# A change to a kernel

A Trainium2 kernel in raw Bass. Each change is traced through the code before it is run; then its result is given, and at the end why.

## The kernel

This version passes the check below. Parts that the changes do not touch are left out, as marked.

~~~python
from collections import namedtuple
from contextlib import ExitStack
import concourse.bass as bass
from concourse import mybir
F32 = mybir.dt.float32
F32R = mybir.dt.float32r
BF16 = mybir.dt.bfloat16
I32 = mybir.dt.int32
U32 = mybir.dt.uint32
ALU = mybir.AluOpType
ACT = mybir.ActivationFunctionType
AX = mybir.AxisListType
P = 128
HEADS = 16
EPS = 1e-5
def due(n):
    return not isinstance(n, int) or n > 0
def at(step, i, count, first=0):
    if first <= i < count:
        step(i)
def build(nc, x, ctx_in, wqT, bq, wkT, bk, wvT, bv, woT, bo, gateT, ebias, w1, w2, w3, out):
    B, S, D = x.shape
    K = ctx_in.shape[1]
    DH = D // HEADS
    E, _, HID = w1.shape
    T = B * S
    SCALE = float(DH) ** -0.5
    QUADS, PAIRS, HALVES = B // 4, B // 2, 2 * B
    HC = (HID + P - 1) // P
    CHUNK = [min(P, HID - c * P) for c in range(HC)]
    EARLY = QUADS * 3 // 4
    PART = EARLY, QUADS - EARLY
    T_OF = [4 * S * n for n in PART]
    CAP = [n + P for n in T_OF]
    NT_OF = [2 * n // P + E - 1 for n in T_OF]
    NT, NT0 = sum(NT_OF), NT_OF[0]
    assert NT0 <= P
    SPARE = (E - 1) * P
    ROW = D + 1
    NOWHERE = 4 * T
    VW = 32
    B_Q = HEADS
    assert S == P and D == P and HEADS == 16 and DH == 8 and B % 4 == 0
    xs_dram = [nc.dram_tensor(f"expert_rows{i}", [E * n + SPARE, ROW], F32, kind="Internal").ap()
               for i, n in enumerate(CAP)]
    qk_dram = nc.dram_tensor("head_rows", [2, P, 4 * P + 4 * K], F32, kind="Internal").ap()
    nm_dram = nc.dram_tensor("maxima", [2, 2 * B_Q * P], F32, kind="Internal").ap()
    y_dram = [nc.dram_tensor(f"expert_results{i}", [2 * n, D], F32, kind="Internal").ap()
              for i, n in enumerate(T_OF)]
    table_dram = nc.dram_tensor("tile_table", [2, 2, P], I32, kind="Internal").ap()
    with ExitStack() as stack:
        def sb(name, shape, dt=F32):
            return stack.enter_context(nc.sbuf_tensor(name, shape, dt))
        def ps(name, shape, dt=F32):
            return stack.enter_context(nc.psum_tensor(name, shape, dt))
        names = iter(range(10 ** 6))
        def sem(name):
            return stack.enter_context(nc.semaphore(name))
# ... lines 59 to 67 left out
        before = sb("before", [P, P], BF16)
# ... lines 69 to 71 left out
        place_of = sb("place_of", [P, B, 2], I32)
        padding = sb("padding", [P, ROW])
        x_s, c_s = sb("x_s", [P, 3, 2 * D]), sb("c_s", [P, 3, 2 * D])
        x2 = sb("x2", [P, B, D])
# ... lines 76 to 82 left out
        QH, QL, KH, KL = slice(0, 2 * P), slice(2 * P, 4 * P), slice(4 * P, 4 * P + 2 * K), slice(4 * P + 2 * K, 4 * P + 4 * K)
# ... lines 84 to 88 left out
        rden, on, onT = sb("rden", [P, 16, 2]), sb("on", [P, 2, D]), sb("onT", [P, 2 * P])
        xn2, xn2T = sb("xn2", [P, 2, 4, D]), sb("xn2T", [P, 4 * P])
        lmax, ex, esum, rsum = sb("lmax", [P, 4]), sb("ex", [P, 4, E]), sb("esum", [P, 4]), sb("rsum", [P, 4])
        prb, biased = sb("prb", [P, 4, E]), sb("biased", [P, 4, E])
        top, topi = sb("top", [P, 4, 8]), sb("topi", [P, 4, 8], U32)
        chosen = sb("chosen", [P, 2, 5, 2, E], BF16)
        gate_w, gates = sb("gate_w", [P, 4, 2, E]), sb("gates", [P, 2, 4, 2])
        row_of = sb("row_of", [P, 2, 5, E])
        place_w, places = sb("place_w", [P, 4, 2, E]), sb("places", [P, 2, 4, 2], I32)
        rows = sb("rows", [P, 2, 2, ROW])
        second_row = sb("second_row", [P, E])
        region_less = sb("region_less", [P, 2, E])
        upto_e = sb("upto_e", [P, E, E])
        cnt, ntile, jump = sb("cnt", [P, E], I32), sb("ntile", [P, E], I32), sb("jump", [P, E])
        part, upto = sb("part", [P, E, E]), sb("upto", [P, E])
        tvec, passed, skip = sb("tvec", [P, 1]), sb("passed", [P, 1]), sb("skip", [P, 1])
        passes, skips = sb("passes", [P, E]), sb("skips", [P, E])
        tile_col = sb("tile_col", [P, 2, 2], I32)
        ends = sb("ends", [1, 2, E], I32)
        t_exp, t_row = sb("t_exp", [1, 8 + (NT + 3) // 4 * 4], I32), sb("t_row", [1, NT], I32)
        NX = 12
        old_q = qs[:, :, :, :, :, :].rearrange("p r s e b q -> p r (s e b q)").bitcast(F32)
        xs = old_q[:, 2, 0:NX * ROW].rearrange("p (q r) -> p q r", q=NX)
        xsT_h, xsT_l = (qk[:, n, 0:4 * P].rearrange("p (q t) -> p q t", q=4) for n in range(2))
        free = 0
# ... lines 114 to 120 left out
        LG, YB = 4, 4
        both = old_q[:, 0:2, :].rearrange("p r n -> p (r n)").rearrange("p (y g k d) -> p y g k d", y=YB, g=LG, k=2)
        score_b, turned_b = ps("score_b", [P, 2, 512]), ps("turned_b", [P, 2, 512])
        u_b, m_a, m_b, m_c = (ps(n, [P, 512]) for n in ("u_b", "m_a", "m_b", "m_c"))
        h1_b, h3_b = (score_b[:, 0, :], score_b[:, 1, :]), (turned_b[:, 0, :], turned_b[:, 1, :])
        hT_b, y_b = m_a, u_b
        def xT_b(t):
            return score_b[:, 1, t * P:t * P + P] if t < 2 else turned_b[:, 1, 0:P] if t == 2 else m_c[:, 0:P]
        weights, ffn_weights, consts = sem("weights"), sem("ffn_weights"), sem("consts")
        late_weights, cleared_q, cleared_v = sem("late_weights"), sem("cleared_q"), sem("cleared_v")
        ready, bo_p, bo_ready = (sem(n) for n in ("ready", "bo_p", "bo_ready"))
        spare_r, linked = sem("spare_r"), sem("linked")
        weights_h, weights_l = sem("weights_h"), sem("weights_l")
        piece_in = [sem(f"piece_in{n}") for n in range(2)]
        ATTENTION = ("stats1 var1 eps1 mean1 rstd1 shift1 xn xbo T T_e qk qh ql kh kl v v_e S max mT nm_e ST exp PV "
                     "U back rden on onT onT_e O x2 stats2 var2 eps2 mean2 rstd2 shift2 xn2 xn2T xn2T_e logits "
                     "lmax lsub ex esum rsum prb biased top topi chosen gate_w gates pos row_of place_w places "
                     "rows placed").split()
        c = namedtuple("Attention", ATTENTION)(*[sem("a_" + n) for n in ATTENTION])
        x_in, c_in = [sem(f"x_in{n}") for n in range(3)], [sem(f"c_in{n}") for n in range(3)]
        qk_out, nm_out, nm_in = sem("qk_out"), sem("nm_out"), sem("nm_in")
        stacked_q, stacked_k = sem("stacked_q"), sem("stacked_k")
        scat = [sem(f"scat{n}") for n in range(2)]
        table, ended, padded, pad_rows = sem("table"), sem("ended"), sem("padded"), sem("pad_rows")
        counted, table_out = sem("counted"), sem("table_out")
        EXPERTS = "xT xT_h xT_l h act hid hT hT_e y y_e".split()
        f = namedtuple("Experts", EXPERTS)(*[sem("f_" + n) for n in EXPERTS])
        tile_in = [sem(f"tile_in{n}") for n in range(NX)]
        tile_out = [sem(f"tile_out{n}") for n in range(4)]
        y_in = [sem(f"y_in{n}") for n in range(YB)]
        added, total, stored = sem("added"), sem("total"), [sem(f"stored{n}") for n in range(YB)]
        block = stack.enter_context(nc.Block())
        N_WEIGHTS, N_LATE, N_CONSTS, N_READY = 7, 5, 18, 3
        PIECES = 2 * E
        STACK_Q, STACK_K = 16 * 6, 16 * 3
        def piece(n):
            e = n // 2
            cols = slice(e * HID, e * HID + HID)
            return (w1, w1_h[:, cols], w1_l[:, cols], e) if n % 2 == 0 else (w3, w3_h[:, cols], w3_l[:, cols], e)
        def tile(step, t):
            if 0 <= t < NT:
                step(t, t % 4)
        def three_passes(eng, out, lhs, rhs, **where):
            (lh, ll), (rh, rl) = lhs, rhs
            eng.matmul(out, lh, rh, start=True, stop=False, **where)
            eng.matmul(out, lh, rl, start=False, stop=False, **where)
            return eng.matmul(out, ll, rh, start=False, stop=True, **where)
        def settled(eng):
            eng.nop(nofuse=True)
        @block.sync
        def _(eng):
            def load_x(p):
                if due(2 * p - 4): eng.wait_ge(c.xn, 2 * p - 4)
                if due(p - 2): eng.wait_ge(c.xbo, p - 2)
                eng.dma_start(x_s[:, p % 3, :].rearrange("p (b d) -> p b d", b=2),
                              x[2 * p:2 * p + 2, :, :].rearrange("b s d -> s b d")).then_inc(x_in[p % 3], 16)
            def load_c(p):
                if due(p - 2): eng.wait_ge(c.T, p - 2)
                eng.dma_start(c_s[0:K, p % 3, :].rearrange("p (b d) -> p b d", b=2),
                              ctx_in[2 * p:2 * p + 2, :, :].rearrange("b k d -> k b d")).then_inc(c_in[p % 3], 16)
            def write_rows(p):
                eng.wait_ge(c.ql, p + 1)
                eng.wait_ge(c.kl, p + 1)
                if due(p - 1):
                    eng.wait_ge(stacked_q, STACK_Q * (p - 1))
                    eng.wait_ge(stacked_k, STACK_K * (p - 1))
                eng.dma_start(qk_dram[p % 2], qk[:, p % 2, :].bitcast(F32)).then_inc(qk_out, 16)
            def stack_q(p):
                eng.wait_ge(qk_out, 16 * (p + 1))
                if due(4 * p - 8): eng.wait_ge(c.ST, 4 * p - 8)
                eng.wait_ge(cleared_q, min(p + 1, 3))
                parts = qk_dram[p % 2].rearrange("(s x e) c -> e x s c", x=16, e=2)
                for t, cols in enumerate((QH, QL, QH)):
                    for e in range(2):
                        eng.dma_start(qs[4 * e + t:P:8, p % 3, :, e, :, :].rearrange("p s b q -> p s (b q)").bitcast(F32),
                                      parts[e, :, :, cols]).then_inc(stacked_q, 16)
            def stack_k(p):
                eng.wait_ge(qk_out, 16 * (p + 1))
                eng.wait_ge(consts, N_CONSTS)
                if due(4 * p - 8): eng.wait_ge(c.ST, 4 * p - 8)
                parts = qk_dram[p % 2].rearrange("(s x) c -> x s c", x=32)
                for t, cols in enumerate((KH, KH, KL)):
                    eng.dma_start(ks[t:P:4, p % 3, :, :].bitcast(F32), parts[:, :, cols]).then_inc(stacked_k, 16)
            def write_maxima(p):
                eng.wait_ge(c.nm_e, p + 1)
                if due(p - 1): eng.wait_ge(nm_in, 16 * (p - 1))
                eng.dma_start(nm_dram[p % 2].rearrange("(h q) -> h q", q=P), nm_s[:, p % 2, :].bitcast(F32)
                              ).then_inc(nm_out, 16)
            def stack_maxima(p):
                eng.wait_ge(nm_out, 16 * (p + 1))
                if due(4 * p - 8): eng.wait_ge(c.ST, 4 * p - 8)
                eng.dma_start(qs[63:P:64, p % 3, :, :, :, :].rearrange("p s e b q -> p (s e b q)").bitcast(F32),
                              nm_dram[p % 2].rearrange("(a n) -> a n", a=2)).then_inc(nm_in, 16)
            def load_piece(n):
                whole, _, _, e = piece(n)
                if due(n - 1): eng.wait_ge(weights_l, n - 1)
                eng.dma_start(w_in[:, n % 2, :], whole[e, :, :]).then_inc(piece_in[n % 2], 16)
# ... lines 218 to 228 left out
            for dst, src in ((bo_b, bo), (eb_b, ebias)):
                n = src.shape[0]
                eng.dma_start(dst[:, :], src.rearrange("(a n) -> a n", a=1).broadcast_to((P, n))).then_inc(late_weights, 16)
            def later(n):
                if 2 <= n < 2 + HC:
# ... lines 234 to 237 left out
                if 5 <= n < 5 + E - 1:
                    if n == 5:
                        eng.wait_ge(pad_rows, 2)
                    for i in range(2):
                        r = E * CAP[i] + (n - 5) * P
                        eng.dma_start(xs_dram[i][r:r + P, :], padding[:, :]).then_inc(spare_r, 16)
            for n in range(-6, QUADS + 6):
                at(write_rows, 2 * n + 6, PAIRS)
# ... lines 246 to 261 left out
            def pad_ends(i):
                eng.wait_ge(ended, i + 1)
                eng.load(end_rows, ends[0:1, i, :])
                for reg in end_rows:
                    row = bass.RuntimeValue.of_register_unchecked(reg).with_bounds(min_val=0, max_val=E * CAP[i] - P)
                    eng.dma_start(xs_dram[i][bass.ds(row, P), :], padding[:, :]).then_inc(padded, 16)
            def write_table(i):
                n, first = NT_OF[i], NT0 * i
                eng.wait_ge(counted, 2 * (i + 1))
                eng.wait_ge(linked, 1)
                for k in range(2):
                    eng.dma_start(table_dram[i, k].rearrange("(p a) -> p a", a=1), tile_col[:, i, k:k + 1]
                                  ).then_inc(table_out, 16)
                eng.wait_ge(table_out, 32 * (i + 1))
                for k, dst in enumerate((t_row[0:1, first:first + n], t_exp[0:1, 4 + first:4 + first + n])):
                    eng.dma_start(dst, table_dram[i, k:k + 1, 0:n]).then_inc(table, 16)
            def tiles_ready(i):
                for h in range(2):
                    eng.wait_ge(scat[h], 16 * 4 * sum(PART[:i + 1]))
                eng.wait_ge(padded, 16 * E * (i + 1))
                eng.wait_ge(spare_r, 16 * 2 * (E - 1))
                eng.wait_ge(table, 32 * (i + 1))
            def tile_load(t, q):
                i = t >= NT0
                if t == 0: eng.wait_ge(c.ST, HALVES - 8)
                if due(t - NX + 1):
                    eng.wait_ge(f.xT, t - NX + 1)
                    eng.wait_ge(tile_out[q], ((t - NX) // 4 + 1) * 16)
                row = eng.value_load(t_row[0:1, t:t + 1], min_val=0, max_val=E * CAP[i] + SPARE - P)
                eng.dma_start(xs[:, t % NX, :], xs_dram[i][bass.ds(row, P), :]).then_inc(tile_in[t % NX], 16)
            def results_there(i):
                for q in range(4):
                    eng.wait_ge(tile_out[q], 16 * ((sum(NT_OF[:i + 1]) - q + 3) // 4))
            def y_load(n):
                q, i = n % YB, n >= EARLY
                if n < YB: eng.wait_ge(c.ST, HALVES)
                if due(n - YB + 1): eng.wait_ge(total, n - YB + 1)
                first = (n - EARLY * i) * LG
                src = y_dram[i].rearrange("(p b k) d -> p b k d", p=P, k=2)[:, first:first + LG, :, :]
                eng.dma_start(both[:, q, :, :, :], src).then_inc(y_in[q], 16)
            pad_ends(0)
# ... lines 303 to 321 left out
        def _(eng):
            made = [0]
            def const(ins):
                ins.then_inc(consts, 1)
                made[0] += 1
                eng.wait_ge(consts, made[0])
# ... lines 328 to 352 left out
            eng.memset(padding[:, 0:D], 0.0).then_inc(pad_rows, 1)
            eng.memset(padding[:, D:ROW].bitcast(I32), NOWHERE).then_inc(pad_rows, 1)
            def clear_values(p):
                part = v1[:, p * 2 * HEADS * VW:(p + 1) * 2 * HEADS * VW]
                eng.memset(part, 0.0).then_inc(cleared_v, 1)
                eng.wait_ge(cleared_v, 2 * p + 1)
                settled(eng)
                eng.memset(part.rearrange("p (n w) -> p n w", w=VW)[:, :, DH:DH + 1], 1.0).then_inc(cleared_v, 1)
            def rstd(m, var, used, eps, mean, rstd_, shift, mv, ve, mn, rs, sh):
                def run(n):
                    h = n % 2
                    eng.wait_ge(var, m * n + m)
                    if due(m * n - m): eng.wait_ge(used, m * n - m)
                    settled(eng)
                    eng.tensor_scalar(ve[:, h, :], mv[:, h, :, 1], EPS, None, ALU.add).then_inc(eps, 1)
                    eng.tensor_scalar(mn[:, h, :], mv[:, h, :, 0], -1.0, None, ALU.mult).then_inc(mean, 1)
                    eng.wait_ge(eps, n + 1)
                    eng.tensor_tensor(rs[:, h, :], ve[:, h, :], minus_half[:, :].broadcast_to((P, m)),
                                      ALU.pow).then_inc(rstd_, 1)
                    eng.wait_ge(rstd_, n + 1)
                    eng.wait_ge(mean, n + 1)
                    settled(eng)
                    eng.tensor_tensor(sh[:, h, :], mn[:, h, :], rs[:, h, :], ALU.mult).then_inc(shift, 1)
                return run
            def keep_input(p):
                if p == 0:
                    eng.wait_ge(bo_ready, 1)
                eng.wait_ge(x_in[p % 3], 16 * (p // 3 + 1))
                settled(eng)
                eng.tensor_tensor(x2[:, 2 * p:2 * p + 2, :], x_s[:, p % 3, :].rearrange("p (b d) -> p b d", b=2),
                                  bo_sum[:, :].unsqueeze(1).broadcast_to((P, 2, D)), ALU.add).then_inc(c.xbo, 1)
            def gated_rows(b):
                n, u, h = b // 4, b % 4, b % 2
                eng.wait_ge(c.gates, n + 1)
                eng.wait_ge(c.xn2, b + 1)
                if due(b - h): eng.wait_ge(scat[h], 16 * (b - h))
                settled(eng)
                eng.tensor_tensor(rows[:, h, :, 0:D], xn2[:, n % 2, u:u + 1, :].broadcast_to((P, 2, D)),
                                  gates[:, n % 2, u, :].unsqueeze(2).broadcast_to((P, 2, D)), ALU.mult).then_inc(c.rows, 1)
                eng.tensor_copy(rows[:, h, :, D:ROW].bitcast(I32),
                                place_of[:, b:b + 1, :].rearrange("p a k -> p k a")).then_inc(c.placed, 1)
            def send(b, k):
                n, u, h = b // 4, b % 4, b % 2
                if k == 0:
                    eng.wait_ge(c.places, n + 1)
                    eng.wait_ge(c.rows, b + 1)
                    eng.wait_ge(c.placed, b + 1)
                    settled(eng)
                eng.indirect_dma_start(
                    xs_dram[n >= EARLY], bass.IndirectOffsetOnAxis(ap=places[:, n % 2, u, k:k + 1], axis=0),
                    rows[:, h, k, :], None).then_inc(scat[h], 16)
            def scatter(b):
                gated_rows(b)
                send(b, 0)
                send(b, 1)
            rstd1 = rstd(2, c.var1, c.xn, c.eps1, c.mean1, c.rstd1, c.shift1, mv1, ve1, mn1, rs1, sh1)
            rstd2 = rstd(4, c.var2, c.xn2, c.eps2, c.mean2, c.rstd2, c.shift2, mv2, ve2, mn2, rs2, sh2)
            for n in range(-6, QUADS - 2):
                at(keep_input, 2 * n + 9, PAIRS)
                at(keep_input, 2 * n + 10, PAIRS)
                at(rstd1, 2 * n + 10, PAIRS)
                at(clear_values, 2 * n + 10, 4)
                at(scatter, 4 * n - 4, B)
                at(scatter, 4 * n - 3, B)
                at(scatter, 4 * n - 2, B)
                at(scatter, 4 * n - 1, B)
                at(rstd2, n + 1, QUADS)
                at(rstd1, 2 * n + 11, PAIRS)
                at(clear_values, 2 * n + 11, 4)
            def results(t, q):
                i = t >= NT0
                eng.wait_ge(f.y_e, t + 1)
                if t < NX: eng.wait_ge(tile_in[t], 16)
                settled(eng)
                where = xs[:, t % NX, D:ROW].bitcast(I32)
                eng.indirect_dma_start(
                    y_dram[i], bass.IndirectOffsetOnAxis(ap=where, axis=0), y_s[:, q, :], None,
                    bounds_check=2 * T_OF[i] - 1, oob_is_err=False).then_inc(tile_out[q], 16)
            def part_of_sending(n):
                b, part = divmod(n, 3)
                if part == 0:
                    gated_rows(b)
                else:
                    send(b, part - 1)
            for r in range(-2, NT + 2):
                tile(results, r - 2)
                if r == 5:
                    rstd2(QUADS - 1)
                for n, first in ((QUADS - 3, -2), (QUADS - 2, 22), (QUADS - 1, 46)):
                    if r in range(first, first + 24, 2):
                        part_of_sending(12 * n + (r - first) // 2)
        @block.vector
        def _(eng):
            def clear_queries(p):
                eng.memset(qs[:, p, :, :, :, :].bitcast(F32), 0.0).then_inc(cleared_q, 1)
            clear_queries(0)
            eng.wait_ge(weights, 16 * N_WEIGHTS)
            for dst, src in ((wq_p, wq_s), (wk_p, wk_s)):
                eng.tensor_scalar(dst[:, :].rearrange("p (h d e) -> p h e d", e=2, d=DH),
                                  src[:, :].rearrange("p (h e d) -> p h e d", e=2, d=DH),
                                  SCALE if src is wq_s else 1.0, None, ALU.mult).then_inc(ready, 1)
            eng.tensor_scalar(bqs_s[:, :], bq_s[:, :], SCALE, None, ALU.mult).then_inc(ready, 1)
            eng.wait_ge(bo_p, 1)
            eng.tensor_tensor(bo_sum[:, :], bo_b[:, :], m_c[:, 0:D], ALU.add).then_inc(bo_ready, 1)
            def stats1(b):
                p, u = b // 2, b % 2
                eng.wait_ge(x_in[p % 3], 16 * (p // 3 + 1))
                if due(b - 3): eng.wait_ge(c.var1, b - 3)
                settled(eng)
                eng.bn_stats(st1[:, b % 4, :], x_s[:, p % 3, u * D:u * D + D]).then_inc(c.stats1, 1)
            def var1(b):
                p, u = b // 2, b % 2
                eng.wait_ge(c.stats1, b + 1)
                if due(p - 1): eng.wait_ge(c.shift1, p - 1)
                settled(eng)
                eng.bn_aggr(mv1[:, p % 2, u, :], st1[:, b % 4, :]).then_inc(c.var1, 1)
            def low_q(p):
                eng.wait_ge(c.qh, p + 1)
                eng.wait_ge(c.kh, p + 1)
                if due(p - 1): eng.wait_ge(qk_out, 16 * (p - 1))
                eng.scalar_tensor_tensor(out=qk[:, p % 2, QL], in0=m_a[:, 0:2 * P], scalar=bqs_s[:, 0:1],
                                         in1=qk[:, p % 2, QH], op0=ALU.add, op1=ALU.subtract).then_inc(c.ql, 1)
            def low_k(p):
                eng.wait_ge(c.qh, p + 1)
                eng.wait_ge(c.kh, p + 1)
                if due(p - 1): eng.wait_ge(qk_out, 16 * (p - 1))
                eng.scalar_tensor_tensor(out=qk[:, p % 2, KL], in0=m_a[:, 2 * P:2 * P + 2 * K], scalar=bk_s[:, 0:1],
                                         in1=qk[:, p % 2, KH], op0=ALU.add, op1=ALU.subtract).then_inc(c.kl, 1)
            def maxima(g):
                p, u, h = g // 4, g // 2 % 2, g % 2
                eng.wait_ge(c.S, g + 1)
                if due(p - 1): eng.wait_ge(c.mT, p - 1)
                eng.tensor_reduce(nm[:, p % 2, :].rearrange("p (a h n u) -> p a h n u", a=2, h=2, u=2)[:, :, h, :, u],
                                  score_b[:, :, 0:4 * K].rearrange("p a (n k) -> p a n k", k=K),
                                  AX.X, ALU.max, negate=True).then_inc(c.max, 1)
            o_all = m_b[:, :].rearrange("p (t w) -> p t w", w=VW)
            def denominators(m):
                eng.wait_ge(c.back, m + 1)
                if due(m): eng.wait_ge(c.on, m)
                eng.reciprocal(rden[:, :, :], o_all[:, :, DH:2 * DH + 2:DH + 1]).then_inc(c.rden, 1)
            def divide(m):
                eng.wait_ge(c.rden, m + 1)
                if due(m): eng.wait_ge(c.onT, m)
                eng.tensor_tensor(on[:, :, :].rearrange("p b (t j d) -> p (b t) j d", j=2, d=DH),
                                  o_all[:, :, 0:2 * DH + 2].rearrange("p t (j e) -> p t j e", j=2)[:, :, :, 0:DH],
                                  rden[:, :, :].unsqueeze(3).broadcast_to((P, 16, 2, DH)), ALU.mult).then_inc(c.on, 1)
            def residual(m):
                eng.wait_ge(c.O, m + 1)
                eng.wait_ge(c.xbo, m + 1)
                two = x2[:, 2 * m:2 * m + 2, :].rearrange("p b d -> p (b d)")
                eng.tensor_tensor(two, m_c[:, 0:2 * D], two, ALU.add).then_inc(c.x2, 1)
            def stats2(b):
                eng.wait_ge(c.x2, b // 2 + 1)
                if due(b - 3): eng.wait_ge(c.var2, b - 3)
                settled(eng)
                eng.bn_stats(st2[:, b % 4, :], x2[:, b, :]).then_inc(c.stats2, 1)
            def var2(b):
                n, u = b // 4, b % 4
                eng.wait_ge(c.stats2, b + 1)
                if due(n - 1): eng.wait_ge(c.shift2, n - 1)
                settled(eng)
                eng.bn_aggr(mv2[:, n % 2, u, :], st2[:, u, :]).then_inc(c.var2, 1)
            logit = m_b[:, 0:4 * E].rearrange("p (b e) -> p b e", e=E)
            def over_e(a):
                return a.unsqueeze(2).broadcast_to((P, 4, E))
            def logit_max(n):
                eng.wait_ge(c.logits, n + 1)
                if due(n): eng.wait_ge(c.lsub, n)
                eng.tensor_reduce(lmax[:, :], logit, AX.X, ALU.max).then_inc(c.lmax, 1)
            def logit_shift(n):
                eng.wait_ge(c.lmax, n + 1)
                if due(n): eng.wait_ge(c.prb, n)
                eng.tensor_tensor(ex[:, :, :], logit, over_e(lmax[:, :]), ALU.subtract).then_inc(c.lsub, 1)
            def ex_sum(n):
                eng.wait_ge(c.ex, n + 1)
                if due(n): eng.wait_ge(c.rsum, n)
                eng.tensor_reduce(esum[:, :], ex[:, :, :], AX.X, ALU.add).then_inc(c.esum, 1)
            def share(n):
                eng.wait_ge(c.esum, n + 1)
                if due(n): eng.wait_ge(c.prb, n)
                eng.reciprocal(rsum[:, :], esum[:, :]).then_inc(c.rsum, 1)
            def probabilities(n):
                eng.wait_ge(c.rsum, n + 1)
                if due(n): eng.wait_ge(c.gate_w, n)
                eng.tensor_tensor(prb[:, :, :], ex[:, :, :], over_e(rsum[:, :]), ALU.mult).then_inc(c.prb, 1)
            def bias(n):
                eng.wait_ge(c.prb, n + 1)
                if due(n): eng.wait_ge(c.topi, 4 * n)
                eng.tensor_tensor(biased[:, :, :], prb[:, :, :], eb_b[:, :].unsqueeze(1).broadcast_to((P, 4, E)),
                                  ALU.add).then_inc(c.biased, 1)
            def best(b):
                eng.wait_ge(c.biased, b // 4 + 1)
                if due(b - 3): eng.wait_ge(c.topi, b - 3)
                settled(eng)
                eng.max(top[:, b % 4, :], biased[:, b % 4, :]).then_inc(c.top, 1)
            def best_index(b):
                eng.wait_ge(c.top, b + 1)
                if due(b // 4): eng.wait_ge(c.chosen, b // 4)
                settled(eng)
                eng.max_index(topi[:, b % 4, :], top[:, b % 4, :], biased[:, b % 4, :]).then_inc(c.topi, 1)
            def one_hot(n):
                eng.wait_ge(c.topi, 4 * n + 4)
                if due(n - 1): eng.wait_ge(c.pos, n - 1)
                if due(n - 1): eng.wait_ge(c.place_w, n - 1)
                eng.tensor_tensor(
                    chosen[:, n % 2, 0:4, :, :],
                    iota_e[:, :].unsqueeze(1).unsqueeze(1).broadcast_to((P, 4, 2, E)),
                    topi[:, :, 0:2].unsqueeze(3).broadcast_to((P, 4, 2, E)), ALU.is_equal).then_inc(c.chosen, 1)
            def gate_parts(n):
                eng.wait_ge(c.chosen, n + 1)
                if due(n): eng.wait_ge(c.gates, n)
                eng.tensor_tensor(gate_w[:, :, :, :], chosen[:, n % 2, 0:4, :, :],
                                  prb[:, :, :].unsqueeze(2).broadcast_to((P, 4, 2, E)), ALU.mult).then_inc(c.gate_w, 1)
            def gate_sums(n):
                eng.wait_ge(c.gate_w, n + 1)
                if due(4 * n - 4): eng.wait_ge(c.rows, 4 * n - 4)
                eng.tensor_reduce(gates[:, n % 2, :, :], gate_w[:, :, :, :], AX.X, ALU.add).then_inc(c.gates, 1)
            def rank(n):
                h = n % 2
                eng.wait_ge(c.pos, n + 1)
                if due(n): eng.wait_ge(c.row_of, n)
                if due(n - 1): eng.wait_ge(c.place_w, n - 1)
                eng.tensor_tensor(
                    row_of[:, h, :, :], m_b[:, 4 * E:9 * E].rearrange("p (b e) -> p b e", e=E),
                    (second_row[:, :] if n == EARLY else row_of[:, 1 - h, 4, :]).unsqueeze(1).broadcast_to((P, 5, E)),
                    ALU.add).then_inc(c.row_of, 1)
            def place_parts(n):
                h = n % 2
                eng.wait_ge(c.row_of, n + 1)
                if due(n): eng.wait_ge(c.places, n)
                eng.tensor_tensor(place_w[:, :, :, :], chosen[:, h, 0:4, :, :],
                                  row_of[:, h, 0:4, :].unsqueeze(2).broadcast_to((P, 4, 2, E)),
                                  ALU.mult).then_inc(c.place_w, 1)
            def place_sums(n):
                eng.wait_ge(c.place_w, n + 1)
                for h in range(2):
                    if due(n - 1): eng.wait_ge(scat[h], 64 * (n - 1))
                with nc.allow_low_precision(reason="row numbers are whole and below 2**24"):
                    eng.tensor_reduce(places[:, n % 2, :, :], place_w[:, :, :, :], AX.X, ALU.add).then_inc(c.places, 1)
            def low_part(n):
                _, high, low, _ = piece(n)
                eng.wait_ge(weights_h, n + 1)
                eng.tensor_tensor(low, w_in[:, n % 2, :], high, ALU.subtract).then_inc(weights_l, 1)
            made = [0]
            def link(ins):
                ins.then_inc(linked, 1)
                made[0] += 1
                eng.wait_ge(linked, made[0])
            def sums(out, parts):
                link(eng.tensor_reduce(out, parts, AX.X, ALU.add))
            def tile_counts(i):
                last = sum(PART[:i + 1])
                eng.wait_ge(c.row_of, last)
                final = row_of[:, (last - 1) % 2, 4, :]
                eng.tensor_copy(ends[:, i, :], final[0:1, :]).then_inc(ended, 1)
                link(eng.tensor_tensor(cnt[:, :], final, region_less[:, i, :], ALU.subtract))
                link(eng.tensor_scalar(ntile[:, :], cnt[:, :], P.bit_length() - 1, None, ALU.logical_shift_right))
                link(eng.tensor_scalar(jump[:, :], ntile[:, :], -float(P), float(CAP[i]), ALU.mult, ALU.add))
                link(eng.tensor_tensor(part[:, :, :], upto_e[:, :, :],
                                       ntile[:, :].unsqueeze(1).broadcast_to((P, E, E)), ALU.mult))
                sums(upto[:, :], part[:, :, :])
            def tile_rows(i):
                link(eng.tensor_tensor(passes[:, :], tvec[:, :].broadcast_to((P, E)), upto[:, :], ALU.is_ge))
                link(eng.tensor_tensor(skips[:, :], passes[:, :], jump[:, :], ALU.mult))
                sums(skip[:, :], skips[:, :])
                sums(passed[:, :], passes[:, :])
                eng.scalar_tensor_tensor(out=tile_col[:, i, 0:1], in0=tvec[:, :], scalar=float(P),
                                         in1=skip[:, :], op0=ALU.mult, op1=ALU.add).then_inc(counted, 1)
                eng.tensor_scalar(tile_col[:, i, 1:2], passed[:, :], float(E - 1), None, ALU.min).then_inc(counted, 1)
            link(eng.memset(t_exp[:, :], 0))
            for n in range(-6, QUADS - 1):
# ... lines 624 to 683 left out
            def gated(t, q):
                h = q % 2
                eng.wait_ge(f.act, t + 1)
                if due(t - 1): eng.wait_ge(f.hT, t - 1)
                eng.tensor_tensor(hid[:, h, :], h3_b[h][:, 0:HID], act[:, h, :], ALU.mult).then_inc(f.hid, 1)
            def hidden(t, q):
                h = q % 2
                eng.wait_ge(f.hT, t + 1)
                if due(t - 1): eng.wait_ge(f.y, t - 1)
                eng.tensor_copy(hidT[:, h, :, :],
                                hT_b[:, 0:HC * P].rearrange("p (c t) -> p c t", c=HC)).then_inc(f.hT_e, 1)
            def tokens_low(t, q):
                eng.wait_ge(f.xT_h, max(t + 1, 2))
                if t == 0: eng.wait_ge(qk_out, 16 * PAIRS)
                if due(t - 3): eng.wait_ge(f.h, t - 3)
                eng.tensor_tensor(xsT_l[:, q, :], xT_b(t), xsT_h[:, q, :], ALU.subtract).then_inc(f.xT_l, 1)
            def add_up(n):
                q, whole = n % YB, x2[:, n * LG:n * LG + LG, :]
                eng.wait_ge(y_in[q], (n - q) * 4 + 16)
                eng.tensor_tensor(whole, whole, both[:, q, :, 0, :], ALU.add).then_inc(added, 1)
                eng.wait_ge(added, n + 1)
                eng.tensor_tensor(whole, whole, both[:, q, :, 1, :], ALU.add).then_inc(total, 1)
            def place(n):
                rank(n)
                place_parts(n)
                gate_sums(n)
                place_sums(n)
# ... lines 711 to 792 left out
        def _(eng):
            eng.wait_ge(ready, N_READY)
            def normalise1(b):
                p, u = b // 2, b % 2
                eng.wait_ge(c.shift1, p + 1)
                if due(p - 1): eng.wait_ge(c.T, p - 1)
                eng.activation(xn[:, b % 4, :], x_s[:, p % 3, u * D:u * D + D], ACT.Identity,
                               bias=sh1[:, p % 2, u:u + 1], scale=rs1[:, p % 2, u:u + 1]).then_inc(c.xn, 1)
            def inputs(p):
                eng.wait_ge(c.T, p + 1)
                if due(p): eng.wait_ge(c.v, p)
                eng.activation(xcT[:, :], m_a[:, 0:2 * P + 2 * K], ACT.Copy).then_inc(c.T_e, 1)
            def high_q(p):
                eng.wait_ge(c.qk, p + 1)
                if due(p - 1): eng.wait_ge(qk_out, 16 * (p - 1))
                eng.activation(qk[:, p % 2, QH], m_a[:, 0:2 * P], ACT.Identity, bias=bqs_s[:, 0:1]).then_inc(c.qh, 1)
            def high_k(p):
                eng.wait_ge(c.qk, p + 1)
                if due(p - 1): eng.wait_ge(qk_out, 16 * (p - 1))
                eng.activation(qk[:, p % 2, KH], m_a[:, 2 * P:2 * P + 2 * K], ACT.Identity,
                               bias=bk_s[:, 0:1]).then_inc(c.kh, 1)
            def values(p):
                part = 2 * HEADS * VW
                eng.wait_ge(c.v, p + 1)
                eng.wait_ge(cleared_v, min(2 * p + 2, 8))
                if due(4 * p - 12): eng.wait_ge(c.PV, 4 * p - 12)
                eng.activation(
                    v1[0:K, p % 4 * part:p % 4 * part + part].rearrange("k (n w) -> k n w", w=VW)[:, :, 0:DH],
                    m_a[0:K, 0:2 * D].rearrange("k (n d) -> k n d", d=DH), ACT.Copy).then_inc(c.v_e, 1)
            def shifts(p):
                eng.wait_ge(c.mT, p + 1)
                if due(p - 1): eng.wait_ge(nm_out, 16 * (p - 1))
                eng.activation(nm_s[:, p % 2, :], m_c[0:2 * HEADS, 0:P], ACT.Copy).then_inc(c.nm_e, 1)
            def exps(g):
                eng.wait_ge(c.ST, g + 1)
                if due(g - 1): eng.wait_ge(c.PV, g - 1)
                eng.activation(pT[0:K, g % 2 * 1024:g % 2 * 1024 + 1024].rearrange("k (a t) -> k a t", a=2),
                               turned_b[0:K, :, :], ACT.Exp).then_inc(c.exp, 1)
            def context(m):
                eng.wait_ge(c.PV, 4 * m + 4)
                if due(m): eng.wait_ge(c.back, m)
                eng.activation(uT[:, :], u_b[:, :], ACT.Copy).then_inc(c.U, 1)
            def heads(m):
                eng.wait_ge(c.onT, m + 1)
                if due(m): eng.wait_ge(c.O, m)
                eng.activation(onT[:, :], m_c[:, 0:2 * P], ACT.Copy).then_inc(c.onT_e, 1)
            def normalise2(b):
                n, u, h = b // 4, b % 4, b // 4 % 2
                eng.wait_ge(c.shift2, n + 1)
                if due(b - 7): eng.wait_ge(c.rows, b - 7)
                if due(n - 1): eng.wait_ge(c.xn2T, n - 1)
                eng.activation(xn2[:, h, u, :], x2[:, b, :], ACT.Identity, bias=sh2[:, h, u:u + 1],
                               scale=rs2[:, h, u:u + 1]).then_inc(c.xn2, 1)
            def normed(n):
                eng.wait_ge(c.xn2T, n + 1)
                if due(n): eng.wait_ge(c.logits, n)
                eng.activation(xn2T[:, :], m_b[:, :], ACT.Copy).then_inc(c.xn2T_e, 1)
            def router(n):
                eng.wait_ge(c.lsub, n + 1)
                eng.activation(ex[:, :, :], ex[:, :, :], ACT.Exp).then_inc(c.ex, 1)
            def high_part(n):
                _, high, _, _ = piece(n)
                eng.wait_ge(piece_in[n % 2], 16 * (n // 2 + 1))
                eng.activation(high, w_in[:, n % 2, :], ACT.Copy).then_inc(weights_h, 1)
# ... lines 857 to 890 left out
            def tokens_high(t, q):
                eng.wait_ge(f.xT, max(t + 1, 2))
                if t == 0: eng.wait_ge(qk_out, 16 * PAIRS)
                if due(t - 3): eng.wait_ge(f.h, t - 3)
                eng.activation(xsT_h[:, q, :], xT_b(t), ACT.Copy).then_inc(f.xT_h, 1)
            def silu(t, q):
                h = q % 2
                eng.wait_ge(f.h, t + 1)
                if due(t - 1): eng.wait_ge(f.hid, t - 1)
                eng.activation(act[:, h, :], h1_b[h][:, 0:HID], ACT.Silu).then_inc(f.act, 1)
            def result(t, q):
                eng.wait_ge(f.y, t + 1)
                if due(t - q): eng.wait_ge(tile_out[q], (t - q) * 4)
                eng.activation(y_s[:, q, :], y_b[:, 0:D], ACT.Copy).then_inc(f.y_e, 1)
            def store(n):
                eng.wait_ge(total, n + 1)
                dst = out.rearrange("b s d -> s b d")[:, n * LG:n * LG + LG, :]
                eng.dma_start(dst, x2[:, n * LG:n * LG + LG, :]).then_inc(stored[n % YB], 16)
# ... lines 909 to 943 left out
        def _(eng):
            eng.wait_ge(consts, N_CONSTS)
            eng.wait_ge(late_weights, 16 * N_LATE)
            eng.matmul(m_c[:, 0:D], bv_s[:, 0:1].broadcast_to((P, P)), wo_s[:, :],
                       start=True, stop=True).then_inc(bo_p, 1)
            eng.wait_ge(bo_ready, 1)
            def keep_clock_up(n, into=m_c):
                for _ in range(n):
                    eng.matmul(into[:, :], ones[:, :], ones[:, 0:1].broadcast_to((P, 512)), start=True, stop=True)
            def turn_inputs(p):
                eng.wait_ge(c_in[p % 3], 16 * (p // 3 + 1))
                eng.wait_ge(c.xn, 2 * p + 2)
                if due(p): eng.wait_ge(c.v_e, p)
                for u in range(2):
                    eng.transpose(m_a[:, u * P:u * P + P], xn[:, (2 * p + u) % 4, :], ident[:, :])
                for u in range(2):
                    ins = eng.transpose(m_a[:, 2 * P + u * K:2 * P + u * K + K], c_s[0:K, p % 3, u * D:u * D + D],
                                        ident[0:K, 0:K])
                ins.then_inc(c.T, 1)
            def project(p):
                if p == 0:
                    eng.wait_ge(ready, N_READY)
                eng.wait_ge(c.T_e, p + 1)
                eng.matmul(m_a[:, 0:2 * P], wq_p[:, :], xcT[:, 0:2 * P], start=True, stop=True)
                eng.matmul(m_a[:, 2 * P:2 * P + 2 * K], wk_p[:, :], xcT[:, 2 * P:2 * P + 2 * K],
                           start=True, stop=True).then_inc(c.qk, 1)
            def values(p):
                eng.wait_ge(c.ql, p + 1)
                eng.wait_ge(c.kl, p + 1)
                for u in range(2):
                    ins = eng.matmul(m_a[0:K, u * D:u * D + D], xcT[:, 2 * P + u * K:2 * P + u * K + K], wv_s[:, :],
                                     start=True, stop=True)
                ins.then_inc(c.v, 1)
# ... lines 977 to 991 left out
            def turn_maxima(p):
                eng.wait_ge(c.max, 4 * p + 4)
                if p % 2 == 1:
                    if due(p - 2): eng.wait_ge(c.onT_e, p - 2)
                if due(p - 2 - p % 2): eng.wait_ge(c.x2, p - 2 - p % 2)
                eng.transpose(m_c[0:2 * HEADS, 0:P], nm[:, p % 2, :], ident[:, :]).then_inc(c.mT, 1)
# ... lines 998 to 1025 left out
            def turn_back(m):
                eng.wait_ge(c.U, m + 1)
                if due(m): eng.wait_ge(c.on, m)
                if m % 2 == 0:
                    if due(m // 2 - 1): eng.wait_ge(c.lsub, m // 2 - 1)
                else:
                    if due((m - 3) // 2): eng.wait_ge(c.row_of, (m - 3) // 2)
                for a in range(4):
                    ins = eng.transpose(m_b[:, a * P:a * P + P], uT[:, a * P:a * P + P], ident[:, :])
                ins.then_inc(c.back, 1)
            def turn_normed(n):
                eng.wait_ge(c.xn2, 4 * n + 4)
                eng.wait_ge(c.on, min(2 * n + 4, PAIRS))
                if due(n): eng.wait_ge(c.row_of, n)
                for u in range(4):
                    ins = eng.transpose(m_b[:, u * P:u * P + P], xn2[:, n % 2, u, :], ident[:, :])
                ins.then_inc(c.xn2T, 1)
            def logits(n):
                eng.wait_ge(c.xn2T_e, n + 1)
                for u in range(4):
                    ins = eng.matmul(m_b[:, u * E:u * E + E], xn2T[:, u * P:u * P + P], gate_s[:, :],
                                     start=True, stop=True)
                ins.then_inc(c.logits, 1)
# ... lines 1049 to 1060 left out
            def turn_heads(m):
                eng.wait_ge(c.on, m + 1)
                eng.wait_ge(c.nm_e, min(m + 3, PAIRS))
                if due(m): eng.wait_ge(c.x2, m)
                for u in range(2):
                    ins = eng.transpose(m_c[:, u * P:u * P + P], on[:, u, :], ident[:, :])
                ins.then_inc(c.onT, 1)
            def out_proj(m):
                eng.wait_ge(c.onT_e, m + 1)
                eng.wait_ge(c.nm_e, min(m + 4 - m % 2, PAIRS))
                for u in range(2):
                    ins = eng.matmul(m_c[:, u * D:u * D + D], onT[:, u * P:u * P + P], wo_s[:, :],
                                     start=True, stop=True)
                ins.then_inc(c.O, 1)
# ... lines 1075 to 1120 left out
            def expert(t, group):
                return eng.snap(near[t - group + 4], min_val=0, max_val=E - 1)
            def experts(group):
                if group < NT0 <= group + 4:
                    eng.wait_ge(table, 64)
                eng.load(near, t_exp[0:1, group:group + 8])
            def tokens(t, q):
                eng.wait_ge(tile_in[t % NX], 16 * (t // NX + 1))
                if t == 0: eng.wait_ge(c.max, HALVES)
                if t == 2: eng.wait_ge(c.exp, HALVES)
                if t == 3: eng.wait_ge(c.x2, PAIRS)
                if t >= 4: eng.wait_ge(f.xT_l, t)
                eng.transpose(xT_b(t), xs[:, t % NX, 0:D], ident[:, :]).then_inc(f.xT, 1)
            def up(t, q):
                h = q % 2
                eng.wait_ge(f.xT_l, 3 if t == 1 else t + 1)
                if due(t - 1): eng.wait_ge(f.hid, t - 1)
                e = expert(t, t - q)
                tok = xsT_h[:, q, :], xsT_l[:, q, :]
                cols = bass.ds(e * HID, HID)
                three_passes(eng, h1_b[h][:, 0:HID], tok, (w1_h[:, cols], w1_l[:, cols]))
                three_passes(eng, h3_b[h][:, 0:HID], tok, (w3_h[:, cols], w3_l[:, cols])).then_inc(f.h, 1)
            def turn_hidden(t, q):
                h = q % 2
                eng.wait_ge(f.hid, t + 1)
                if due(t): eng.wait_ge(f.hT_e, t)
                for k in range(HC):
                    ins = eng.transpose(hT_b[0:CHUNK[k], k * P:k * P + P],
                                        hid[:, h, k * P:k * P + CHUNK[k]], ident[:, :])
                ins.then_inc(f.hT, 1)
            def down(t, q):
                h = q % 2
                eng.wait_ge(f.hT_e, t + 1)
                if due(t): eng.wait_ge(f.y_e, t)
                e = expert(t, t - t % 4 if q == 0 else t - t % 4 + 4)
                for k in range(HC):
                    ins = eng.matmul(y_b[:, 0:D], hidT[0:CHUNK[k], h, k, :],
                                     w2_s[0:CHUNK[k], k, bass.ds(e * D, D)],
                                     start=(k == 0), stop=(k == HC - 1))
                ins.then_inc(f.y, 1)
            def last_quads(r):
                for n, first in ((QUADS - 2, 3), (QUADS - 1, 23)):
                    if r == first: turn_normed(n)
                    if r == first + 2: logits(n)
                    if r == first + 12: ranks(n)
# ... lines 1166 to 1181 left out
def kernel(**inputs):
# ... lines 1183 to 1195 left out
    for name, value in laid.items():
        a = np.ascontiguousarray(value)
        arrays[f"in_{name}"] = a
        args[name] = nc.dram_tensor(f"in_{name}", a.shape, mybir.dt.from_np(a.dtype), kind="ExternalInput").ap()
    out = nc.dram_tensor("out_0", laid["x"].shape, F32, kind="ExternalOutput").ap()
# ... lines 1201 to 1204 left out
~~~

## The check

Each version is built for the chip and then run in the instruction-level simulator with its race detector on. The run must end, and the outputs must be finite and agree with the reference within bounds. A version can fail by a data race, a semaphore race, a deadlock, NaN or inf, wrong values, a read of memory that it has not written, or a refusal by the build. The simulator fills memory that was never written with NaN and refuses most reads of bytes that still belong to an earlier tile.

## Change 1, to the kernel above

~~~diff
--- before.py
+++ after.py
@@ -95,8 +95,8 @@
         gate_w, gates = sb("gate_w", [P, 4, 2, E]), sb("gates", [P, 2, 4, 2])
         row_of = sb("row_of", [P, 2, 5, E])
         place_w, places = sb("place_w", [P, 4, 2, E]), sb("places", [P, 2, 4, 2], I32)
-        rows = sb("rows", [P, 2, 2, ROW])
-        second_row = sb("second_row", [P, E])
+        rows = sb("rows", [P, 4, 2, ROW])
+        second_row, spacer = sb("second_row", [P, E]), sb("spacer", [P, 32])
         region_less = sb("region_less", [P, 2, E])
         upto_e = sb("upto_e", [P, E, E])
         cnt, ntile, jump = sb("cnt", [P, E], I32), sb("ntile", [P, E], I32), sb("jump", [P, E])
@@ -129,7 +129,7 @@
         weights, ffn_weights, consts = sem("weights"), sem("ffn_weights"), sem("consts")
         late_weights, cleared_q, cleared_v = sem("late_weights"), sem("cleared_q"), sem("cleared_v")
         ready, bo_p, bo_ready = (sem(n) for n in ("ready", "bo_p", "bo_ready"))
-        spare_r, linked = sem("spare_r"), sem("linked")
+        spare_r, linked, spaced = sem("spare_r"), sem("linked"), sem("spaced")
         weights_h, weights_l = sem("weights_h"), sem("weights_l")
         piece_in = [sem(f"piece_in{n}") for n in range(2)]
         ATTENTION = ("stats1 var1 eps1 mean1 rstd1 shift1 xn xbo T T_e qk qh ql kh kl v v_e S max mT nm_e ST exp PV "
@@ -140,7 +140,7 @@
         x_in, c_in = [sem(f"x_in{n}") for n in range(3)], [sem(f"c_in{n}") for n in range(3)]
         qk_out, nm_out, nm_in = sem("qk_out"), sem("nm_out"), sem("nm_in")
         stacked_q, stacked_k = sem("stacked_q"), sem("stacked_k")
-        scat = [sem(f"scat{n}") for n in range(2)]
+        scat = [sem(f"scat{n}") for n in range(4)]
         table, ended, padded, pad_rows = sem("table"), sem("ended"), sem("padded"), sem("pad_rows")
         counted, table_out = sem("counted"), sem("table_out")
         EXPERTS = "xT xT_h xT_l h act hid hT hT_e y y_e".split()
@@ -276,8 +276,8 @@
                 for k, dst in enumerate((t_row[0:1, first:first + n], t_exp[0:1, 4 + first:4 + first + n])):
                     eng.dma_start(dst, table_dram[i, k:k + 1, 0:n]).then_inc(table, 16)
             def tiles_ready(i):
-                for h in range(2):
-                    eng.wait_ge(scat[h], 16 * 4 * sum(PART[:i + 1]))
+                for u in range(4):
+                    eng.wait_ge(scat[u], 32 * sum(PART[:i + 1]))
                 eng.wait_ge(padded, 16 * E * (i + 1))
                 eng.wait_ge(spare_r, 16 * 2 * (E - 1))
                 eng.wait_ge(table, 32 * (i + 1))
@@ -381,29 +381,37 @@
                 settled(eng)
                 eng.tensor_tensor(x2[:, 2 * p:2 * p + 2, :], x_s[:, p % 3, :].rearrange("p (b d) -> p b d", b=2),
                                   bo_sum[:, :].unsqueeze(1).broadcast_to((P, 2, D)), ALU.add).then_inc(c.xbo, 1)
-            def gated_rows(b):
-                n, u, h = b // 4, b % 4, b % 2
-                eng.wait_ge(c.gates, n + 1)
-                eng.wait_ge(c.xn2, b + 1)
-                if due(b - h): eng.wait_ge(scat[h], 16 * (b - h))
-                settled(eng)
-                eng.tensor_tensor(rows[:, h, :, 0:D], xn2[:, n % 2, u:u + 1, :].broadcast_to((P, 2, D)),
-                                  gates[:, n % 2, u, :].unsqueeze(2).broadcast_to((P, 2, D)), ALU.mult).then_inc(c.rows, 1)
-                eng.tensor_copy(rows[:, h, :, D:ROW].bitcast(I32),
-                                place_of[:, b:b + 1, :].rearrange("p a k -> p k a")).then_inc(c.placed, 1)
+            def gated_row(b, k):
+                n, u = b // 4, b % 4
+                if k == 0:
+                    eng.wait_ge(c.gates, n + 1)
+                    eng.wait_ge(c.xn2, b + 1)
+                    if due(n): eng.wait_ge(scat[u], 32 * n)
+                    settled(eng)
+                eng.tensor_tensor(rows[:, u, k, 0:D], xn2[:, n % 2, u, :],
+                                  gates[:, n % 2, u, k:k + 1].broadcast_to((P, D)), ALU.mult).then_inc(c.rows, 1)
+            def placed_row(b, k):
+                eng.tensor_copy(rows[:, b % 4, k, D:ROW].bitcast(I32), place_of[:, b, k:k + 1]).then_inc(c.placed, 1)
             def send(b, k):
-                n, u, h = b // 4, b % 4, b % 2
+                n, u = b // 4, b % 4
                 if k == 0:
                     eng.wait_ge(c.places, n + 1)
-                    eng.wait_ge(c.rows, b + 1)
-                    eng.wait_ge(c.placed, b + 1)
-                    settled(eng)
+                eng.wait_ge(c.rows, 2 * b + k + 1)
+                eng.wait_ge(c.placed, 2 * b + k + 1)
+                settled(eng)
                 eng.indirect_dma_start(
                     xs_dram[n >= EARLY], bass.IndirectOffsetOnAxis(ap=places[:, n % 2, u, k:k + 1], axis=0),
-                    rows[:, h, k, :], None).then_inc(scat[h], 16)
-            def scatter(b):
-                gated_rows(b)
+                    rows[:, u, k, :], None).then_inc(scat[u], 16)
+            def scatter(b, ahead=True):
+                if b % 4 == 0:
+                    gated_row(b, 0)
+                    placed_row(b, 0)
+                gated_row(b, 1)
                 send(b, 0)
+                placed_row(b, 1)
+                if b % 4 < 3 and ahead:
+                    gated_row(b + 1, 0)
+                    placed_row(b + 1, 0)
                 send(b, 1)
             rstd1 = rstd(2, c.var1, c.xn, c.eps1, c.mean1, c.rstd1, c.shift1, mv1, ve1, mn1, rs1, sh1)
             rstd2 = rstd(4, c.var2, c.xn2, c.eps2, c.mean2, c.rstd2, c.shift2, mv2, ve2, mn2, rs2, sh2)
@@ -428,19 +436,27 @@
                 eng.indirect_dma_start(
                     y_dram[i], bass.IndirectOffsetOnAxis(ap=where, axis=0), y_s[:, q, :], None,
                     bounds_check=2 * T_OF[i] - 1, oob_is_err=False).then_inc(tile_out[q], 16)
-            def part_of_sending(n):
-                b, part = divmod(n, 3)
-                if part == 0:
-                    gated_rows(b)
-                else:
-                    send(b, part - 1)
-            for r in range(-2, NT + 2):
+            def send_alone(b, k):
+                gated_row(b, k)
+                placed_row(b, k)
+                send(b, k)
+            def space():
+                if due(spaces[0]): eng.wait_ge(spaced, spaces[0])
+                eng.memset(spacer[:, :], 0.0).then_inc(spaced, 1)
+                spaces[0] += 1
+            first, sends = 4 * (QUADS - 3), 2 * 4 * 3
+            scatter(first)
+            scatter(first + 1, ahead=False)
+            placed, spaces = 4, [0]
+            for r in range(2, NT + 2):
                 tile(results, r - 2)
+                if placed < sends: space()
                 if r == 5:
                     rstd2(QUADS - 1)
-                for n, first in ((QUADS - 3, -2), (QUADS - 2, 22), (QUADS - 1, 46)):
-                    if r in range(first, first + 24, 2):
-                        part_of_sending(12 * n + (r - first) // 2)
+                if r % 4 == 0 and placed < sends:
+                    send_alone(first + placed // 2, placed % 2)
+                    space()
+                    placed += 1
         @block.vector
         def _(eng):
             def clear_queries(p):
@@ -565,7 +581,7 @@
                                   prb[:, :, :].unsqueeze(2).broadcast_to((P, 4, 2, E)), ALU.mult).then_inc(c.gate_w, 1)
             def gate_sums(n):
                 eng.wait_ge(c.gate_w, n + 1)
-                if due(4 * n - 4): eng.wait_ge(c.rows, 4 * n - 4)
+                if due(4 * n - 4): eng.wait_ge(c.rows, 8 * n - 8)
                 eng.tensor_reduce(gates[:, n % 2, :, :], gate_w[:, :, :, :], AX.X, ALU.add).then_inc(c.gates, 1)
             def rank(n):
                 h = n % 2
@@ -585,8 +601,8 @@
                                   ALU.mult).then_inc(c.place_w, 1)
             def place_sums(n):
                 eng.wait_ge(c.place_w, n + 1)
-                for h in range(2):
-                    if due(n - 1): eng.wait_ge(scat[h], 64 * (n - 1))
+                for u in range(4):
+                    if due(n - 1): eng.wait_ge(scat[u], 32 * (n - 1))
                 with nc.allow_low_precision(reason="row numbers are whole and below 2**24"):
                     eng.tensor_reduce(places[:, n % 2, :, :], place_w[:, :, :, :], AX.X, ALU.add).then_inc(c.places, 1)
             def low_part(n):
@@ -839,7 +855,7 @@
             def normalise2(b):
                 n, u, h = b // 4, b % 4, b // 4 % 2
                 eng.wait_ge(c.shift2, n + 1)
-                if due(b - 7): eng.wait_ge(c.rows, b - 7)
+                if due(b - 7): eng.wait_ge(c.rows, 2 * b - 14)
                 if due(n - 1): eng.wait_ge(c.xn2T, n - 1)
                 eng.activation(xn2[:, h, u, :], x2[:, b, :], ACT.Identity, bias=sh2[:, h, u:u + 1],
                                scale=rs2[:, h, u:u + 1]).then_inc(c.xn2, 1)
~~~

### Trace

1. The hunks, in order.
 - `rows` grows from `[P, 2, 2, ROW]` to `[P, 4, 2, ROW]`; `spacer` `[P, 32]` is new.
 - The semaphore `spaced` is new.
 - `scat` becomes four semaphores.
 - `tiles_ready` (sync) waits on `scat[u]`, u = 0..3, for `32 * sum(PART[:i + 1])`.
 - On gpsimd, `gated_rows` splits into `gated_row(b, k)` and `placed_row(b, k)`. `send` waits for every k, and `scatter` works one row ahead.
 - The gpsimd tail: two scatters before the loop, then `send_alone` at every fourth r, with `space()` memsets.
 - `gate_sums` waits `c.rows` at `8 * n - 8`; `place_sums` waits four `scat` at `32 * (n - 1)`; `normalise2` waits `c.rows` at `2 * b - 14`.

2. Space and names. `rows` goes from 2064 to 4128 bytes per partition, and `spacer` adds 128. The growth is about 2.2 KB and the total cannot be formed from the printed lines. Semaphores grow by three on roughly 130, against the 256 on the core, of which some are reserved. `spacer` is only written, so no read can meet unwritten bytes. `placed`, `spaces` and `first` are assigned before any call of `space` or `send_alone`.

3. Operands. `rows[:, u, k, 0:D]` is `[P, D]`, `xn2[:, n % 2, u, :]` is `[P, D]`, and `gates[:, n % 2, u, k:k + 1].broadcast_to((P, D))` is a `[P, 1]` spread with step 0. All are SBUF, which gpsimd may use. `rows[:, b % 4, k, D:ROW].bitcast(I32)` and `place_of[:, b, k:k + 1]` are both `[P, 1]`, both I32. The scatter source `rows[:, u, k, :]` still holds 129 words per partition. The operands are legal.

4. Do the rows come out in the order that the counts assume? For b = 0, `scatter` issues gated(0,0), placed(0,0), gated(0,1), send(0,0), placed(0,1), gated(1,0), placed(1,0), send(0,1). For b = 1: gated(1,1), send(1,0), placed(1,1), gated(2,0), placed(2,0), send(1,1). For b = 3 there is no row ahead, and b = 4 starts with its own k = 0 pair. Both counters therefore advance as (0,0), (0,1), (1,0), and so on. `eng.wait_ge(c.rows, 2 * b + k + 1)` is exact: send(1,0) waits for 3, which is gated(1,0). The same holds for `c.placed`.
 In `scatter`, gated(b,1) can be in flight while send(b,0) waits for 2b+1. Could it satisfy that wait early? Each Q7 core takes instructions in order, and an instruction completes only when all eight cores have, so gated(b,0) counts first. The Trainium skill warns that consecutive Pool instructions are not a barrier between cores; the two semaphore waits before each DMA supply it.

5. Reuse of `rows[:, u]`. Before (b, 0) stands `if due(n): eng.wait_ge(scat[u], 32 * n)`. Slot u gets two sends of 16 per quad, so 32n means that all sends of quads 0..n-1 from that slot have landed. For n = 0 it is skipped; for n = 1, u = 2, it is 32. The k = 1 write follows on the same queue behind that wait. The rows written ahead, (b+1, 0), use another slot, u+1, and perform their own wait. While send(b,0) reads k = 0, only k = 1 bytes or another slot are written. Closed.

6. Can a wait on `scat` be met by different increments? A DMA semaphore may mix two DMAs in flight, so partial sums matter. The value 32n is the total of both sends of every earlier quad in slot u. The sends of quad n in slot u are issued only after the Pool wait at 32n has passed. Hence no later increment can fill in for a missing one, in `place_sums` at `32 * (n - 1)` or in `tiles_ready` at `32 * sum(...)`. The old 64 per quad over two semaphores equals 32 over four. Closed.

7. `places` and `gates` reuse. `place_sums(n)` overwrites `places[:, n % 2]`, read by the sends of quad n-2. `32 * (n - 1)` on all four slots covers quads 0..n-2. `gate_sums(n)` waits `8 * n - 8` = two rows for each of 4(n-1) batches, again quads 0..n-2. Closed.

8. `xn2` reuse. `normalise2(b)` overwrites the slot that batch b-8 used. Both gated rows of b-8 are counted at 2(b-7) = 2b-14. For b = 8 this is 2: gated(0,0) and gated(0,1). Closed.

9. The tail's coverage. The main loop's last n is QUADS-3, whose scatters are 4n-4..4n-1, quad QUADS-4. The tail starts at `first = 4 * (QUADS - 3)`. `scatter(first)` prepares (first+1, 0); `scatter(first + 1, ahead=False)` uses it and prepares nothing more. Four sends are done and `placed` is 4. `send_alone(first + 2, 0)` runs at r = 4, (first+2, 1) at r = 8, (first+3, 1) at r = 16, quad QUADS-2 from r = 20, quad QUADS-1 from r = 52, and the 24th send (`placed` = 23) at r = 80. Nothing is sent twice or missed if NT + 1 is at least 80.

10. `space()`. The first call has no wait; call m waits `spaced` at m before the next memset of the same bytes. Write after write is ordered, and the count matches one increment per call. Neither `rstd2` nor `results` shares those bytes.

11. Can the later last send deadlock? It comes after results(78), while tiles from NT0 on need every send through `tiles_ready(1)`. Tile 78 must be below NT0 = 8 * EARLY + E - 1. The shapes are not printed. The passing version sent last at r = 68 after results(66), so NT0 is at least 67. With B = 64, EARLY is 12 and NT0 is at least 96, which leaves room; in that case NT + 1 also exceeds 80. With B = 32 and few experts the passing version itself could not have run. Sizes between leave a narrow doubt. The call site of `tiles_ready(1)` is left out.

12. Can an earlier send stall? Quad QUADS-2 needs `c.places` at r = 20, earlier than before (gates at 22, places at 24). TensorE runs `ranks` for it at `first + 12` = 15. With Pool stopped at r = 20, results(18) is issued, `result(22)` on ScalarE still gets its `tile_out`, and tile loads reach t = 30 through the 12 slots. So VectorE can reach that quad's `place_sums` call without more from Pool. Its exact round is in the left-out lines. `place_sums(QUADS - 2)` waits for `scat` of quads up to QUADS-4, sent before the loop.

13. The other direction: `normalise2` for quad QUADS-1 needs rows of quad QUADS-3. Batch first+2 is finished at r = 8 (it was 10), and first+3 at r = 16 (the same). `place_sums(QUADS - 1)` needs the sends of that quad, done at r = 16 instead of 20. The first two batches come before any result, needing only quad QUADS-3's places, which the old r = 0 send also needed first. `tiles_ready(0)` needs quads below EARLY; with QUADS = 16 these are 0..11, all sent in the main loop. No new cycle appears.

14. Weighing. The riskiest new access is the `rows` slot rewritten under an indirect DMA; `eng.wait_ge(scat[u], 32 * n)` closes it. Every rescaled count agrees with its producer. What remains is a possible stall from the changed tail timing against unseen lines, which the slot slack makes unlikely. The forecast is a pass.

Verdict before the run: it passes the check (chance of passing: 86 in 100).

### Result

The version passed the check. It also gave the right result on a Trainium2 chip.

## Why change 1 passed

A near version failed with a semaphore race:

~~~text
SemaphoreRace: Pool (I-3858) waits for semaphore $186 scat0 >= 32, which can be met by Pool (I-3748) (incremented it to 16), Pool (I-3760) (incremented it to 32) and also by Pool (I-3788) (incremented it to 48), Pool (I-3800) (incremented it to 64): on hardware the wait may pass after either.
~~~

From that version to this one (the hunks that bear on the fault; 4 others are left out):

~~~diff
--- before.py
+++ after.py
@@ -141,5 +141,5 @@
         qk_out, nm_out, nm_in = sem("qk_out"), sem("nm_out"), sem("nm_in")
         stacked_q, stacked_k = sem("stacked_q"), sem("stacked_k")
-        scat = [sem(f"scat{n}") for n in range(2)]
+        scat = [sem(f"scat{n}") for n in range(4)]
         table, ended, padded, pad_rows = sem("table"), sem("ended"), sem("padded"), sem("pad_rows")
         counted, table_out = sem("counted"), sem("table_out")
@@ -277,6 +277,6 @@
                     eng.dma_start(dst, table_dram[i, k:k + 1, 0:n]).then_inc(table, 16)
             def tiles_ready(i):
-                for h in range(2):
-                    eng.wait_ge(scat[h], 16 * 4 * sum(PART[:i + 1]))
+                for u in range(4):
+                    eng.wait_ge(scat[u], 32 * sum(PART[:i + 1]))
                 eng.wait_ge(padded, 16 * E * (i + 1))
                 eng.wait_ge(spare_r, 16 * 2 * (E - 1))
@@ -383,9 +383,9 @@
                                   bo_sum[:, :].unsqueeze(1).broadcast_to((P, 2, D)), ALU.add).then_inc(c.xbo, 1)
             def gated_row(b, k):
-                n, u, h = b // 4, b % 4, b % 2
+                n, u = b // 4, b % 4
                 if k == 0:
                     eng.wait_ge(c.gates, n + 1)
                     eng.wait_ge(c.xn2, b + 1)
-                    if due(b - 3): eng.wait_ge(scat[h], 16 * (b - h - 2))
+                    if due(n): eng.wait_ge(scat[u], 32 * n)
                     settled(eng)
                 eng.tensor_tensor(rows[:, u, k, 0:D], xn2[:, n % 2, u, :],
@@ -402,6 +402,6 @@
                 eng.indirect_dma_start(
                     xs_dram[n >= EARLY], bass.IndirectOffsetOnAxis(ap=places[:, n % 2, u, k:k + 1], axis=0),
-                    rows[:, u, k, :], None).then_inc(scat[h], 16)
-            def scatter(b):
+                    rows[:, u, k, :], None).then_inc(scat[u], 16)
+            def scatter(b, ahead=True):
                 if b % 4 == 0:
                     gated_row(b, 0)
@@ -599,6 +602,6 @@
             def place_sums(n):
                 eng.wait_ge(c.place_w, n + 1)
-                for h in range(2):
-                    if due(n - 1): eng.wait_ge(scat[h], 64 * (n - 1))
+                for u in range(4):
+                    if due(n - 1): eng.wait_ge(scat[u], 32 * (n - 1))
                 with nc.allow_low_precision(reason="row numbers are whole and below 2**24"):
                     eng.tensor_reduce(places[:, n % 2, :, :], place_w[:, :, :, :], AX.X, ALU.add).then_inc(c.places, 1)
~~~

Most exposed is the slot-reuse wait before a `rows` slot is rewritten. In the near version `gated_row` waited `scat[h]` for `16 * (b - h - 2)`, with two batches' sends on one semaphore. At b = 4 that is `scat0 >= 32`. By then batches 0 and 2 have each issued two sends, totalling 64. The message lists exactly these increments, to 16, 32, 48 and 64, so batch 2's can stand in for batch 0's; Among the values of `16 * (b - h - 2)`, only b = 4 asks `scat0` for 32, so I-3858 is that wait.

The Trainium skill gives the rule: engines of one DMA finish independently, so two DMAs in flight on one semaphore can satisfy a partial count. It advises one semaphore per in-flight slot.

The version has `scat[u]` and `if due(n): eng.wait_ge(scat[u], 32 * n)`. For b = 4 the value is again 32, but only batch 0's two sends can have raised `scat[0]`. The wait always asks for everything issued on that semaphore. Because quad n's sends follow it, `place_sums` at `32 * (n - 1)` and `tiles_ready` at `32 * sum(PART[:i + 1])` cannot be met early either.

The original was safe with two semaphores because `16 * (b - h)` was the full total: 64 at b = 4.

The trace in hindsight. Step 6 decided it, with step 5: it asked whether other increments could meet a `scat` wait and closed this by the Pool wait at 32n. Recounted: 128 per quad is 64 over two semaphores and 32 over four; the last send falls at r = 80; 130 semaphores stood before the three new ones. Step 11 rested on unprinted shapes and a guessed B, and steps 12 and 13 on left-out lines, among them the round of VectorE's `place_sums` call. The pass, and the correct chip result, settle those stall doubts for the shapes run; no run at other shapes is shown.

To carry over. When a change lets more DMAs stay in flight on a shared semaphore, check that each wait asks for the full total issued by then, or that every increment it does not count is ordered after the wait or after the increments it counts; otherwise give each buffer slot its own semaphore, and recount the waits on other engines.
